# A change to a kernel

A Trainium2 kernel in raw Bass. Each change is traced through the code before it is run; then its result is given, and at the end why.

## The inputs

From the reference program:

~~~python
kernel_name = 'mk_macaron_d4_jaxref_r8_a52e1c'
~~~

The reference program's inputs, by name, type and shape:

~~~text
L0_attn_x: float32 [8, 256, 128]
L0_attn_w_qkv: float32 [128, 384]
L0_attn_w_out: float32 [128, 128]
L0_ffn_wqkv: float32 [2, 128, 1536]
L0_ffn_q_scale: float32 [2, 64]
L0_ffn_k_scale: float32 [2, 64]
L0_ffn_wo: float32 [2, 512, 128]
L0_ffn_ln_g: float32 [2, 128]
L0_ffn_ln_b: float32 [2, 128]
L0_ffn_w1: float32 [2, 128, 682]
L0_ffn_b1: float32 [2, 682]
L0_ffn_w2: float32 [2, 341, 128]
L0_ffn_b2: float32 [2, 128]
L1_attn_w_qkv: float32 [128, 384]
L1_attn_b_qkv: float32 [384]
L1_attn_w_out: float32 [128, 128]
L1_attn_b_out: float32 [128]
L1_ffn_W_fc: float32 [512, 128]
L1_ffn_W_proj: float32 [128, 512]
L2_attn_random_phases: float32 [128]
L2_attn_W_mag: float32 [128, 128]
L2_attn_b_mag: float32 [128]
L2_attn_W_q: float32 [128, 128]
L2_attn_b_q: float32 [128]
L2_attn_ln_g: float32 [512]
L2_attn_ln_b: float32 [512]
L2_attn_W1: float32 [256, 512]
L2_attn_b1: float32 [256]
L2_attn_W2: float32 [128, 256]
L2_attn_b2: float32 [128]
L2_ffn_W: float32 [128, 128]
L2_ffn_b: float32 [128]
L2_ffn_V_r: float32 [128, 32]
L2_ffn_C: float32 [128, 32]
L3_attn_gamma: float32 [128]
L3_attn_w_qkva: float32 [384, 128]
L3_ffn_ln1_g: float32 [128]
L3_ffn_ln1_b: float32 [128]
L3_ffn_ln2_g: float32 [128]
L3_ffn_ln2_b: float32 [128]
L3_ffn_mha_wq: float32 [2, 128, 16, 8]
L3_ffn_mha_bq: float32 [2, 16, 8]
L3_ffn_mha_wk: float32 [2, 128, 16, 8]
L3_ffn_mha_bk: float32 [2, 16, 8]
L3_ffn_mha_wv: float32 [2, 128, 16, 8]
L3_ffn_mha_bv: float32 [2, 16, 8]
L3_ffn_mha_wo: float32 [2, 16, 8, 128]
L3_ffn_mha_bo: float32 [2, 128]
L3_ffn_mha_rw: float32 [128, 2]
L3_ffn_mha_rb: float32 [2]
L3_ffn_ffn_rw: float32 [128, 8]
L3_ffn_ffn_rb: float32 [8]
L3_ffn_fw1: float32 [8, 128, 256]
L3_ffn_fw2: float32 [8, 256, 128]
~~~

## The kernel

This version passes the check below. Parts that the changes do not touch are left out, as marked.

~~~python
from contextlib import ExitStack
import numpy as np
import concourse.bass as bass
from concourse import mybir
F32 = mybir.dt.float32
BF16 = mybir.dt.bfloat16
ALU = mybir.AluOpType
ACT = mybir.ActivationFunctionType
AXX = mybir.AxisListType.X
P = 128
BATCH, SEQ = 8, 256
TOKENS = BATCH * SEQ
CHUNK = 512
NCHUNK = TOKENS // CHUNK
PER = CHUNK // SEQ
BANK = 512
BANKS = 8
MASKED = -3.0e38
DEPTH, L0_HEADS, L0_DIM, WINDOW = 2, 8, 64, 64
INNER = L0_HEADS * L0_DIM
HID = int(P * 4 * 2 / 3)
HID_BLOCKS = [(i, min(P, HID - i)) for i in range(0, HID, P)]
SPIKE_HID, SPIKE_STEPS, BETA = 4 * P, 5, 0.9
HEADS, KD = 16, P // 16
M_EXPERTS, EXPERTS, TOP_K, FF = 2, 8, 2, 2 * P
RANK = 32
class Token:
    def __init__(self, stage):
        self.stage, self.waited_for, self.sem, self.value = stage, False, None, None
class Queue:
    def __init__(self, program, name):
        self.program, self.name, self.items, self.last, self.held = program, name, [], None, []
    def __call__(self, method, *args, w=(), **kw):
        token = Token(self.program.stage)
        waits = [t for t in list(w) + self.held if t is not None]
        self.held = []
        for t in waits:
            t.waited_for = True
        self.items.append((method, args, kw, waits, token))
        self.last = token
        return token
    def dma(self, out, in_, sem, w=()):
        token = Token(None)
        sem.value += 16
        token.waited_for, token.sem, token.value = True, sem.sem, sem.value
        waits = [t for t in w if t is not None]
        for t in waits:
            t.waited_for = True
        self.items.append((None, (out, in_), {}, waits, token))
        return token
    def count(self, sems):
        reached = {}
        for _, _, _, _, t in self.items:
            if t.waited_for and t.sem is None:
                key = (self.name, t.stage)
                if key not in sems:
                    sems[key] = self.program.sem(f"{self.name}_stage{t.stage}")
                reached[key] = reached.get(key, 0) + 1
                t.sem, t.value = sems[key], reached[key]
    def emit(self, eng):
        passed = {}
        for method, args, kw, waits, token in self.items:
# ... lines 63 to 66 left out
            if method is None:
                eng.dma_start(*args).then_inc(token.sem, 16)
            else:
                done = method(*args, **kw)
                if token.waited_for:
                    done.then_inc(token.sem, 1)
class Counter:
    def __init__(self, sem):
        self.sem, self.value = sem, 0
class Program:
    def __init__(self, nc, ctx):
        self.nc, self.ctx, self.stage = nc, ctx, 0
        self.pe, self.act, self.dve, self.pool, self.sp = (
            Queue(self, n) for n in ("tensor", "scalar", "vector", "gpsimd", "sync"))
        self.engines = [self.pe, self.act, self.dve, self.pool]
    def sem(self, name):
        return self.ctx.enter_context(self.nc.semaphore(name))
    def counter(self, name):
        return Counter(self.sem(name))
    def sbuf(self, name, shape, dtype=F32):
        return self.ctx.enter_context(self.nc.sbuf_tensor(name, shape, dtype))
    def next_stage(self):
        last = [q.last for q in self.engines if q.last is not None]
        for q in self.engines:
            q.held = q.held + last
        self.stage += 1
class Arena:
    def __init__(self, whole, columns):
        self.whole, self.columns, self.used = whole, columns, 0
    def reset(self):
        self.used = 0
    def take(self, columns, rows=P):
        at = self.used
        self.used += columns
        assert self.used <= self.columns, (self.used, self.columns)
        return self.whole[0:rows, at:at + columns]
    def take_bf16(self, columns, rows=P):
        return self.take((columns + 1) // 2, rows).bitcast(BF16)
def packed(parts):
    at, out = 0, {}
    for name, columns in parts:
        out[name] = (at, columns)
        at += columns
    return out, at
COLUMNS = ([f"L0_{n}{l}" for l in range(DEPTH) for n in ("qs", "qsr", "ks", "ksr", "lg", "lb", "b2")]
# ... lines 112 to 116 left out
COL = {n: i for i, n in enumerate(COLUMNS)}
ROUTE = M_EXPERTS + EXPERTS
CONST, CONST_N = packed([("ident", P), ("center", P), ("mean", P), ("causal_q", P), ("causal_k", P),
# ... lines 120 to 123 left out
TILEROW_N = 4 * P
ROWS, ROWS_N = packed([("ones", SEQ)] + [(f"{x}{a}", P) for a in ("L1_0", "L3_0", "L3_1") for x in "qkv"])
PARTS = 3
SLOTS = ((0, 0), (1, 0), (2, 0), (0, 1), (1, 1), (0, 2))
STACK = 96
W, W_N = {}, {}
for _l in range(DEPTH):
    W[f"L0f{_l}"], W_N[f"L0f{_l}"] = packed([("qkv", 3 * INNER), ("rot", 2 * INNER), ("wo", INNER),
                                             ("w1", 2 * HID), ("w2", len(HID_BLOCKS) * P)])
W["L0a"], W_N["L0a"] = packed([("qT", P), ("kT", P), ("vT", P), ("out", P)])
# ... lines 134 to 140 left out
def program(nc, ins, out, stages=tuple(range(12))):
    with ExitStack() as ctx:
        pr = Program(nc, ctx)
        pe, act, dve, pool, sp = pr.pe, pr.act, pr.dve, pr.pool, pr.sp
        T, V, S, G = nc.tensor, nc.vector, nc.scalar, nc.gpsimd
        pool_queue = pool
        def pool(method, *args, w=(), **kw):
            return pool_queue(method, *args, w=list(w) + [pool_queue.last], **kw)
        X = pr.sbuf("residual", [P, TOKENS])
# ... lines 150 to 160 left out
        fold = pr.sbuf("folded", [P, 10 * P])
        probs = pr.sbuf("probs", [P, 16 * BATCH])
        ARENA = 21150
        arena = Arena(pr.sbuf("arena", [P, ARENA]), ARENA)
        ps = ctx.enter_context(nc.psum_tensor("ps", [P, BANKS, BANK], F32))
        bank_free = [None] * BANKS
        def K(name):
            at, n = CONST[name]
            return const[:, at:at + n]
        def C(name):
            return cols[:, COL[name]:COL[name] + 1]
        def R(name):
            at, n = ROWS[name]
            return rows[0:1, at:at + n]
        def wp(group, name):
            at, n = W[group][name]
            return wt[group][:, at:at + n]
        def mm(o, lhsT, rhs, start=True, stop=True, w=()):
            return pe(T.matmul, o, lhsT, rhs, start=start, stop=stop, skip_group_check=True, w=w)
        def seqs(ap, n=PER):
            return ap.rearrange("p (b s) -> p b s", b=n)
        def table(ap, n=PER):
            return ap.unsqueeze(1).to_broadcast([ap.shape[0], n, SEQ])
        loads = {}
        def load(name, dst, src):
            loads[name] = sp.dma(dst, src, pr.counter(f"loaded_{name}"))
# ... lines 187 to 201 left out
        def layernorm(src, dst, eps, ready, scale=None, shift=None, work=None):
# ... lines 203 to 205 left out
            for c in range(NCHUNK):
                cs = slice(c * CHUNK, (c + 1) * CHUNK)
                a = 2 * c
                before = ready[c] if isinstance(ready[c], list) else [ready[c]]
                m = mm(ps[:, a, :], K("center"), src[:, cs], w=[bank_free[a], loads["const"]] + before)
                squared.append(act(S.activation, sq[:, cs], ps[:, a, :], ACT.Square, w=[m]))
                centred.append(act(S.activation, xc[:, cs], ps[:, a, :], ACT.Copy))
                bank_free[a] = centred[-1]
            for c in range(NCHUNK):
# ... lines 215 to 233 left out
        def start_stage():
            pr.next_stage()
            arena.reset()
        x_ready = [loads["x"]] * NCHUNK
        class Steps:
            def __init__(self):
                self.later = []
            def after(self, steps, fn):
                self.later.append([steps, fn])
            def tick(self):
                for x in self.later:
                    x[0] -= 1
                due = [x[1] for x in self.later if x[0] <= 0]
                self.later = [x for x in self.later if x[0] > 0]
                for fn in due:
                    fn()
            def flush(self):
                while self.later:
                    self.tick()
        class Attention(Steps):
            def __init__(self, heads, dim, scale, q1, k1, masks_q, masks_k, o_heads, banks2):
# ... lines 255 to 260 left out
                self.split = [arena.take_bf16(SEQ, 96) for _ in range(2)]
                self.rest = arena.take(SEQ, 32)
                self.mid = arena.take_bf16(SEQ, 32)
                self.pt = [arena.take(self.at_once * BANK) for _ in range(2)]
# ... lines 265 to 269 left out
                self.zeroed = [dve(V.memset, s, 0.0) for s in self.split]
                self.turn, self.later = 0, []
                self.raw, self.raw_read = [arena.take(BANK)] * 2, None
                bank_free[6] = dve(V.memset, ps[:, 6, :], 0.0, w=[bank_free[6]])
            def pass1(self, n, q, k, ready):
                i, H = n % 2, self.heads
                mx = self.mx[i].rearrange("p (t h) -> p t h", t=2)
                ks, nk = self.q1
                n0 = SEQ if not self.masks_q else P
                found = []
                def scores(h):
                    bank = h % 2
                    m = mm(ps[:, bank, 0:n0], q(h)[:, 0:P], k(h)[:, 0:n0], stop=not self.masks_q,
                           w=[bank_free[bank]] + ready)
                    if self.masks_q:
                        mm(ps[:, bank, 0:P], ident_b[:], self.masks_q[0], start=False)
                    m = mm(ps[:, bank, n0:n0 + nk], q(h)[:, P:SEQ], k(h)[:, ks:ks + nk], stop=not self.masks_q)
                    if self.masks_q:
                        mk = self.masks_q[1]
                        m = mm(ps[:, bank, n0 + nk - mk.shape[1]:n0 + nk], ident_b[:], mk, start=False)
                    free = self.max_read[i] if h == 0 else None
                    if n0 == nk:
                        m = dve(V.tensor_reduce, mx[:, :, h:h + 1], ps[:, bank, 0:2 * nk].rearrange("p (t s) -> p t s", t=2),
                                AXX, ALU.max, w=[m, free])
                    else:
                        dve(V.tensor_reduce, mx[:, 0, h:h + 1], ps[:, bank, 0:n0], AXX, ALU.max, w=[m, free])
                        m = dve(V.tensor_reduce, mx[:, 1, h:h + 1], ps[:, bank, n0:n0 + nk], AXX, ALU.max)
                    bank_free[bank] = m
                    found.append(m)
                    self.tick()
                def split():
# ... lines 301 to 303 left out
                    self.max_read[i] = tr
                    src, s, r1 = ps[0:H, 7, 0:SEQ], self.split[i], self.rest[0:H, :]
                    hi = dve(V.tensor_copy, s[0:H, :], src, w=[tr, self.split_read[i], self.zeroed[i]])
                    a = dve(V.tensor_tensor, r1, src, s[0:H, :], ALU.subtract, w=[hi, self.lo_done])
# ... lines 308 to 311 left out
                    self.split_done[i] = self.lo_done
                return [lambda h=h: scores(h) for h in range(H)] + [lambda: self.after(1, split)]
            def pass2(self, n, q, k, v, ready, finish):
                i, H, G = n % 2, self.heads, self.at_once
                (i0, n0), (i1, n1) = self.k1
                def group(h0):
# ... lines 318 to 338 left out
                    for bank in banks:
                        bank_free[bank] = e
                    self.after(2, lambda: self.weigh(n, h0, u, pt, e, v, finish))
                    self.tick()
                return [lambda h=h: group(h) for h in range(0, H, G)]
            def weigh(self, n, h0, u, pt, e, v, finish):
                (i0, n0), (i1, n1) = self.k1
# ... lines 346 to 351 left out
                if h % 8 == 7:
                    r = h // 8
                    self.unit_read(n, o)
                    copied = act(S.activation, self.raw[r], ps[:, 6, :], ACT.Copy, w=[o, self.raw_read])
                    bank_free[6] = copied
                    self.after(2, lambda: self.turn_back(n, r, copied, finish))
            def turn_back(self, n, r, copied, finish):
                for a in range(4):
# ... lines 360 to 365 left out
                rinv = self.rinv[r][:, 0:16]
                inv = dve(V.reciprocal, rinv, rows32[:, :, self.dim:self.dim + 1].rearrange("p a d -> p (a d)"), w=[tr])
                factor = self.factor(n)
                if factor is not None:
                    inv = dve(V.tensor_scalar, rinv, rinv, factor, None, ALU.mult, w=[inv])
                ctxv = self.ctx[k].rearrange("p (t q) -> p t q", t=2)[:, :, r * 64:(r + 1) * 64]
                c = dve(V.tensor_tensor, ctxv.rearrange("p t (a d) -> p t a d", d=self.dim),
                        rows32[:, :, 0:self.dim].rearrange("p (t a) d -> p t a d", t=2),
                        rinv.rearrange("p (t a) -> p t a", t=2).unsqueeze(3).to_broadcast([P, 2, 8, self.dim]),
                        ALU.mult, w=[inv, self.ctx_read[k]])
                bank_free[7] = c
                if r == 1:
                    self.after(2, lambda: self.turn_again(n, k, c, finish))
            def turn_again(self, n, k, c, finish):
                for t in range(2):
                    tr = pe(T.transpose, ps[:, 7, t * P:(t + 1) * P], self.ctx[k][:, t * P:(t + 1) * P], K("ident"), w=[c, bank_free[7]])
                self.ctx_read[k] = tr
                finish(tr)
        def interleave(*lists):
            total = max(len(x) for x in lists)
            at = [0] * len(lists)
            for i in range(total):
                for j, x in enumerate(lists):
                    while at[j] < len(x) and at[j] * total < (i + 1) * len(x):
                        x[at[j]]()
                        at[j] += 1
        def run_units(count, prepare, first, second, att):
            for n in range(count + 2):
                interleave(prepare(n) if n < count else [],
                           first(n - 1) if 0 <= n - 1 < count else [],
                           second(n - 2) if 0 <= n - 2 < count else [])
            att.flush()
        def l0_layer(l, last, x_in):
            start_stage()
            w0 = f"L0f{l}"
            ready = [loads[w0], loads["cols"], loads["const"], loads["tilerow"]]
            H = arena.take(TOKENS)
            oT = [arena.take(4 * SEQ).rearrange("p (j s) -> p j s", j=4) for _ in range(2)]
            tabs = [arena.take(2 * SEQ) for _ in range(2)]
            qk = [arena.take(8 * SEQ).rearrange("p (j s) -> p j s", j=8) for _ in range(2)]
            prod = [arena.take(2 * SEQ) for _ in range(2)]
            sqs = arena.take(8 * SEQ).rearrange("p (j s) -> p j s", j=8)
            rn, rn_rest = arena.take(SEQ), arena.take(SEQ)
            rn_part = [arena.take_bf16(SEQ) for _ in range(3)]
            rq = [arena.take(2 * L0_HEADS).rearrange("p (t h) -> p t h", t=2) for _ in range(2)]
            va = [arena.take(2 * INNER).rearrange("p (t c) -> p t c", t=2) for _ in range(2)]
            S0, S1 = P, 3 * WINDOW
            prob = [arena.take(S0 + S1) for _ in range(3)]
            diag = [arena.take(2 * P) for _ in range(2)]
            probT = [arena.take(S0 + S1) for _ in range(4)]
            stat = [arena.take(6) for _ in range(4)]
            prob_sum = [arena.take(2) for _ in range(4)]
            steps = Steps()
            for bank in (2, 3):
                bank_free[bank] = dve(V.memset, ps[:, bank, :], 0.0, w=[bank_free[bank]])
            for tab, at, tname, cname in ((0, 0, "cos_q", "qs"), (0, 1, "sin_q", "qsr"), (1, 0, "cos_k", "ks"), (1, 1, "sin_k", "ksr")):
                tab_ready = dve(V.tensor_scalar, tabs[tab][:, at * SEQ:(at + 1) * SEQ], K(tname), C(f"L0_{cname}{l}"), None,
                                ALU.mult, w=[loads["cols"], loads["const"]])
            def shifted(src, dst, ready_c, cs):
                lower = act(S.activation, dst[0:64, cs], src[0:64, cs], ACT.Copy, w=[ready_c])
                dv, sv = seqs(dst[64:P, cs]), seqs(src[64:P, cs])
                dve(V.memset, dv[:, :, 0:1], 0.0)
                return [lower, dve(V.tensor_copy, dv[:, :, 1:SEQ], sv[:, :, 0:SEQ - 1], w=[ready_c])]
            h_done = [shifted(X0, H, x_in[c], slice(c * CHUNK, (c + 1) * CHUNK)) for c in range(NCHUNK)]
            normed, v_done = [None] * BATCH, [None] * BATCH
            qk_read, va_read, sq_read, prod_read, rn_read = [None] * 2, [None] * 2, [None], [None] * 2, [None]
            rq_done, rq_read, rn_split, rn_part_read = [None] * 2, [None] * 2, [None], [None]
            o_read, x1 = [None] * 2, [None] * BATCH
            prob_read, diag_read, probT_read = [None] * 3, [None] * 2, [None] * 4
            def prepare(b):
                i, bs = b % 2, slice(b * SEQ, (b + 1) * SEQ)
                Q, squares, placed = qk[i], [], []
                def block(j):
                    bank, k = 4 + j % 2, j % 2
                    mm(ps[:, bank, 0:SEQ], wp(w0, "qkv")[:, j * P:(j + 1) * P], H[:, bs],
                       w=[bank_free[bank]] + h_done[b // PER] + ready)
                    m = mm(ps[:, bank, SEQ:2 * SEQ], wp(w0, "rot")[:, j * P:(j + 1) * P], H[:, bs])
                    sq = act(S.activation, sqs[:, j, :], ps[:, bank, 0:SEQ], ACT.Square, w=[m, sq_read[0]])
                    squares.append(sq)
                    pd = dve(V.tensor_tensor, prod[k], ps[:, bank, :], tabs[j // 4], ALU.mult,
                             w=[sq, prod_read[k], tab_ready])
                    bank_free[bank] = pd
                    prod_read[k] = pool(G.tensor_tensor, Q[:, j, :], prod[k][:, 0:SEQ], prod[k][:, SEQ:2 * SEQ], ALU.add,
                                        w=[pd, qk_read[i]])
                    placed.append(prod_read[k])
                def norms():
                    for j in range(8):
                        g = j % 4
                        m = mm(ps[32 * g:32 * g + 32, 7, 0:SEQ], K("normsel")[:, j * 32:(j + 1) * 32], sqs[:, j, :], start=j < 4, stop=j >= 4,
                               w=[squares[-1], bank_free[7]])
                    sq_read[0] = m
                    root = act(S.activation, rn, ps[:, 7, 0:SEQ], ACT.Sqrt, bias=C("zero"), w=[m, rn_read[0], rn_split[0]])
                    bank_free[7] = root
                    clipped = dve(V.tensor_scalar, rn, rn, 1e-12, None, ALU.max, w=[root])
                    inverse.append(dve(V.reciprocal, rn, rn, w=[clipped]))
                    hi = dve(V.tensor_copy, rn_part[0], rn, w=[inverse[0]])
                    rest = dve(V.scalar_tensor_tensor, rn_rest, rn_part[0], C("past_hi"), rn, ALU.mult, ALU.add, w=[hi])
                    mid = dve(V.tensor_copy, rn_part[1], rn_rest, w=[rest])
                    rn_split[0] = dve(V.scalar_tensor_tensor, rn_part[2], rn_part[1], C("past_mid"), rn_rest, ALU.mult, ALU.add,
                                      w=[mid, rn_part_read[0]])
                    splits.append(rn_split[0])
                inverse, splits = [], []
                def columns():
                    for t in range(2):
                        tr = pe(T.transpose, ps[:, 7, t * P:(t + 1) * P], rn[:, t * P:(t + 1) * P], K("ident"), w=[inverse[0], bank_free[7]])
                    rn_read[0] = tr
                    rq_done[i] = dve(V.tensor_copy, rq[i].rearrange("p t (g e) -> p t g e", g=4),
                                     ps[:, 7, 0:SEQ].rearrange("p (t g r) -> p t g r", t=2, g=4)[:, :, :, 0:2], w=[tr, rq_read[i]])
                    bank_free[7] = rq_done[i]
                def spread(j):
                    for x in range(2):
                        m = mm(ps[:, 7, x * SEQ:(x + 1) * SEQ], headsel[:, j - 4 + x, :], rn_part[2],
                               w=[bank_free[7], splits[0], headsel_done])
                    rn_part_read[0] = m
                    normed[b] = dve(V.tensor_tensor, Q[:, j:j + 2, :], Q[:, j:j + 2, :],
                                    ps[:, 7, :].rearrange("p (x s) -> p x s", x=2), ALU.mult, w=[m, placed[j + 1]])
                    bank_free[7] = normed[b]
                def values(t):
                    tok = slice(b * SEQ + t * P, b * SEQ + (t + 1) * P)
                    bank = 4 + t
                    m = mm(ps[:, bank, :], H[:, tok], wp(w0, "qkv")[:, 2 * INNER:3 * INNER], w=[bank_free[bank]])
                    v_done[b] = act(S.activation, va[i][:, t, :], ps[:, bank, :], ACT.Copy, w=[m, va_read[i]])
                    bank_free[bank] = v_done[b]
                return ([lambda j=j: block(j) for j in range(8)] + [norms] + [lambda t=t: values(t) for t in range(2)]
                        + [columns] + [lambda j=j: spread(j) for j in (4, 6)])
            def attend(b):
                i = b % 2
                def scores(h):
                    bank, r, c, u, d, st = h % 2, L0_DIM * (h % 2), h // 2, h % 3, h % 2, stat[h % 4]
                    q, k = qk[i][r:r + L0_DIM, c, :], qk[i][r:r + L0_DIM, 4 + c, :]
                    mm(ps[:, bank, 0:S0], q[:, 0:P], k[:, 0:P], stop=False, w=[bank_free[bank], normed[b]])
                    m0 = mm(ps[:, bank, 0:S0], ident_b[:], local_q1[:, WINDOW:], start=False)
                    mm(ps[:, bank, S0:S0 + S1], q[:, P:SEQ], k[:, WINDOW:SEQ], stop=False)
                    m1 = mm(ps[:, bank, S0:S0 + S1], ident_b[:], local_q1, start=False)
                    top, bias, total, inv = st[:, 0:2], st[:, 2:4], prob_sum[h % 4], st[:, 4:6]
                    dve(V.tensor_reduce, top[:, 0:1], ps[:, bank, 0:S0], AXX, ALU.max, w=[m1])
                    t1 = dve(V.tensor_reduce, top[:, 1:2], ps[:, bank, S0:S0 + S1], AXX, ALU.max)
                    shift = dve(V.scalar_tensor_tensor, bias, top, -1.0, rq[i][:, :, h], ALU.mult, ALU.mult, w=[t1, rq_done[i]])
                    for t, (at, n) in enumerate(((0, S0), (S0, S1))):
                        e = act(S.activation, prob[u][:, at:at + n], ps[:, bank, at:at + n], ACT.Exp, bias=bias[:, t:t + 1],
                                scale=rq[i][:, t, h:h + 1], accum_out=total[:, t:t + 1], w=[shift, prob_read[u]])
                    bank_free[bank] = e
                    rv = dve(V.reciprocal, inv, total, w=[e])
                    for t in range(2):
                        dg = dve(V.tensor_scalar, diag[d][:, t * P:(t + 1) * P], K("ident"), inv[:, t:t + 1], None, ALU.mult,
                                 w=[rv, diag_read[d]])
                    if h == L0_HEADS - 1:
                        rq_read[i], qk_read[i] = e, m1
                    steps.after(2, lambda: turn(h, u, d, dg))
                    steps.tick()
                def turn(h, u, d, dg):
                    bank, w_ = 2 + h % 2, h % 4
                    mm(ps[:, bank, 0:P], prob[u][:, 0:P], diag[d][:, 0:P], w=[bank_free[bank], dg])
                    mm(ps[:, bank, P:2 * P], prob[u][:, S0 + WINDOW:S0 + S1], diag[d][:, P:2 * P])
                    m = mm(ps[WINDOW:P, bank, 2 * P:2 * P + WINDOW], prob[u][:, S0:S0 + WINDOW], diag[d][:, P:P + WINDOW])
                    prob_read[u] = diag_read[d] = m
                    cp = act(S.activation, probT[w_], ps[:, bank, 0:S0 + S1], ACT.Copy, w=[m, probT_read[w_]])
                    bank_free[bank] = cp
                    if h % 2 == 1:
                        steps.after(2, lambda: weigh(h - 1, cp))
                def weigh(h0, cp):
                    for part in range(3):
                        for h in (h0, h0 + 1):
                            r, pt = L0_DIM * (h % 2), probT[h % 4]
                            out_ = ps[r:r + L0_DIM, 6, :]
                            v0, v1 = (va[i][:, t, h * L0_DIM:(h + 1) * L0_DIM] for t in range(2))
                            if part == 0:
                                mm(out_[:, 0:P], v0, pt[:, 0:P], w=[bank_free[6], cp, v_done[b]])
                            elif part == 1:
                                mm(out_[:, P:2 * P], v1, pt[:, P:2 * P], stop=False)
                            else:
                                o = mm(out_[:, P:P + WINDOW], v0[WINDOW:P], pt[WINDOW:P, 2 * P:2 * P + WINDOW], start=False)
                            probT_read[h % 4] = o if part == 2 else None
                    k, j = b % 2, h0 // 2
                    copied = act(S.activation, oT[k][:, j, :], ps[:, 6, 0:SEQ], ACT.Copy, w=[o, o_read[k]])
                    bank_free[6] = copied
                    if j == 3:
                        va_read[i] = o
                        steps.after(2, lambda: project(copied))
                def project(copied):
                    k = b % 2
                    for jj in range(4):
                        y = mm(ps[:, 7, 0:SEQ], wp(w0, "wo")[:, jj * P:(jj + 1) * P], oT[k][:, jj, :], start=jj == 0,
                               stop=jj == 3, w=[bank_free[7], copied])
                    o_read[k] = y
                    bs = slice(b * SEQ, (b + 1) * SEQ)
                    x1[b] = dve(V.tensor_tensor, X0[:, bs], X0[:, bs], ps[:, 7, 0:SEQ], ALU.add, w=[y])
                    bank_free[7] = x1[b]
                return [lambda h=h: scores(h) for h in range(L0_HEADS)]
            for n in range(BATCH + 1):
                interleave(prepare(n) if n < BATCH else [], attend(n - 1) if n else [])
            steps.flush()
            x1 = [x1[PER * c + PER - 1] for c in range(NCHUNK)]
            start_stage()
            H2 = arena.take(TOKENS)
            N2 = arena.take(TOKENS)
            work = (arena.take(TOKENS), arena.take(TOKENS))
            g = [arena.take(CHUNK) for _ in range(2)]
            hh = [arena.take(3 * CHUNK) for _ in range(2)]
            h_done = [shifted(X0, H2, x1[c], slice(c * CHUNK, (c + 1) * CHUNK)) for c in range(NCHUNK)]
            n_done = layernorm(H2, N2, "eps5", h_done, f"L0_lg{l}", f"L0_lb{l}", work)
            out_done = []
            g_read, hh_read = [None, None], [None, None]
            for c in range(NCHUNK):
                cs = slice(c * CHUNK, (c + 1) * CHUNK)
                k = c % 2
                for j, (at, n) in enumerate(HID_BLOCKS):
                    a, gb = 2 * (j % 2), 2 * (j % 2) + 1
                    u = j % 2
                    pa = mm(ps[0:n, a, :], wp(w0, "w1")[:, at:at + n], N2[:, cs], w=[bank_free[a], n_done[c], loads[w0]])
                    pg = mm(ps[0:n, gb, :], wp(w0, "w1")[:, HID + at:HID + at + n], N2[:, cs], w=[bank_free[gb]])
                    ge = act(S.activation, g[u][0:n, :], ps[0:n, gb, :], ACT.Gelu,
                             bias=C(f"L0_b1{l}_{3 + j}")[0:n, :], w=[pg, g_read[u]])
                    bank_free[gb] = ge
                    pr_ = dve(V.scalar_tensor_tensor, hh[k][0:n, j * CHUNK:(j + 1) * CHUNK], ps[0:n, a, :],
                              C(f"L0_b1{l}_{j}")[0:n, :], g[u][0:n, :], ALU.add, ALU.mult, w=[ge, pa, hh_read[k]])
                    bank_free[a] = pr_
                    g_read[u] = pr_
                ob = 4 + c % 2
                for j, (at, n) in enumerate(HID_BLOCKS):
                    y = mm(ps[:, ob, :], wp(w0, "w2")[0:n, j * P:(j + 1) * P], hh[k][0:n, j * CHUNK:(j + 1) * CHUNK],
                           start=j == 0, stop=j == 2, w=[bank_free[ob], pr_])
                hh_read[k] = y
                xx = dve(V.scalar_tensor_tensor, X0[:, cs], ps[:, ob, :], C(f"L0_b2{l}"), X0[:, cs], ALU.add, ALU.add, w=[y])
                bank_free[ob] = xx
                if last:
                    xx = dve(V.scalar_tensor_tensor, X[:, cs], X0[:, cs], 0.5, X[:, cs], ALU.mult, ALU.add, w=[xx])
                out_done.append(xx)
            return out_done
        def l0_ffn(x_ready):
            start_stage()
            done = layernorm(X, X0, "eps5", x_ready, work=(arena.take(TOKENS), arena.take(TOKENS)))
            for l in range(DEPTH):
                done = l0_layer(l, l == DEPTH - 1, done)
            return done
        def l0_attn(x_ready):
# ... lines 602 to 605 left out
            for i, (wn, dn) in enumerate(spec):
                bk = 0 if i < 4 else 1
                m = mm(ps[:, bk, (i % 4) * P:(i % 4 + 1) * P], wp("L0a", wn), DFT[dn],
                       w=[bank_free[bk], loads["L0a"], loads["const"]])
            for i, dn in enumerate(("idft1", "idft2")):
                m = mm(ps[:, 1, (2 + i) * P:(3 + i) * P], K(dn), wp("L0a", "out"))
            e0 = act(S.activation, fold[:, 0:BANK], ps[:, 0, :], ACT.Copy, w=[m])
            folded = act(S.activation, fold[:, BANK:2 * BANK], ps[:, 1, :], ACT.Copy)
            bank_free[0] = bank_free[1] = folded
            k1, kv, cum, t2 = (arena.take(TOKENS) for _ in range(4))
            keep = arena.take(TOKENS)
            kp = dve(V.memset, keep, 1.0)
            kp = dve(V.memset, seqs(keep, BATCH)[:, :, 0:1], 0.0, w=[kp])
            out = []
            for c in range(NCHUNK):
                cs = slice(c * CHUNK, (c + 1) * CHUNK)
                prj = []
                for i in range(6):
                    b = i if i < 4 else i + 0
                    prj.append(mm(ps[:, b, :], fold[:, i * P:(i + 1) * P], h[:, cs],
                                  w=[bank_free[b], done[c], folded]))
                c1 = act(S.activation, k1[:, cs], ps[:, 0, :], ACT.Copy, w=[prj[0]])
                c2 = act(S.activation, t2[:, cs], ps[:, 1, :], ACT.Copy, w=[prj[1]])
                bank_free[0], bank_free[1] = c1, c2
                a1 = dve(V.tensor_tensor, k1[:, cs], k1[:, cs], ps[:, 2, :], ALU.mult, w=[c1, prj[2]])
# ... lines 631 to 644 left out
        DFT = {"dft_k1": K("dft_k1"), "dft_k2": K("dft_k2"), "dft_v2": K("dft_v2"), "dft_v1": K("dft_v1")}
        def l1_ffn(x_ready):
# ... lines 647 to 653 left out
            for c in range(NCHUNK):
# ... lines 655 to 668 left out
                rl_read[k] = yy
                d = act(S.activation, y[:, cs], ps[:, ob, :], ACT.Copy, w=[yy])
                bank_free[ob] = d
                d = dve(V.tensor_scalar, mem[:, cs], y[:, cs], -1.0, None, ALU.mult, w=[d])
# ... lines 673 to 679 left out
        scratch = nc.dram_tensor("scratch", (3, 2, PARTS, P, SEQ), BF16, kind="Internal").ap()
        written = [pr.counter(f"parts_written{i}") for i in range(3)]
        stacked = [pr.counter(f"stack_loaded{i}") for i in range(3)]
        class SmallHeads:
            def __init__(self, group, name, members, h, h_ready, masks_q, masks_k, finish, free_after, buffer2, factor):
# ... lines 685 to 688 left out
                self.q, self.k = [t[0:STACK, 0] for t in stacks], [t[0:STACK, 1] for t in stacks]
                self.cleared = [pool(G.memset, whole[i][0:STACK, :], 0.0, w=free_after if i == 2 else []) for i in range(3)]
                self.parts = [arena.take_bf16(2 * PARTS * SEQ).rearrange("p (x a s) -> p x a s", x=2, a=PARTS) for _ in range(1)]
                self.rest = arena.take(2 * SEQ)
                self.va = [arena.take(2 * HEADS * (KD + 1)).rearrange("p (t h d) -> p t h d", t=2, h=HEADS) for _ in range(3)]
                for v in self.va:
                    self.ones = dve(V.memset, v[:, :, :, KD:KD + 1], 1.0)
                self.att = Attention(HEADS, KD, float(1.0 / np.sqrt(np.float32(KD))), (0, SEQ),
                                     ((0, SEQ), (P, P) if masks_q else (0, SEQ)), masks_q, masks_k, 8, ((2, 3), (4, 5)))
                self.att.factor, self.att.unit_read = factor, self.unit_read
                self.loaded, self.v_done = [None] * 3, [None] * 3
                self.stack_read, self.parts_written, self.rest_read = [None] * 3, [None] * 2, None
            def unit_read(self, n, o):
                self.stack_read[n % 3] = o
            def prepare(self, n):
                b, m, i, k = n // self.members, n % self.members, n % 3, 0
                bs, ms = slice(b * SEQ, (b + 1) * SEQ), slice(m * P, (m + 1) * P)
                g, tag, ready = self.group, f"{self.name}_{m}", [self.h_ready[b // PER], loads[self.group], loads["rows"]]
                parts, rest = self.parts[k], self.rest
                both = lambda ap: ap.rearrange("p (x s) -> p x s", x=2)
                def qk():
                    for x, xn in enumerate("qk"):
                        o = ps[:, 7, x * SEQ:(x + 1) * SEQ]
                        mm(o, wp(g, "w" + xn)[:, ms], self.h[:, bs], stop=False, w=[bank_free[7]] + ready)
                        mp_ = mm(o, R(xn + tag), R("ones"), start=False)
                    hi = act(S.activation, parts[:, :, 0, :], both(ps[:, 7, :]), ACT.Copy, w=[mp_, self.parts_written[k]])
                    r1 = dve(V.tensor_tensor, both(rest), both(ps[:, 7, :]), parts[:, :, 0, :], ALU.subtract,
                             w=[hi, self.rest_read])
                    bank_free[7] = r1
                    mid = act(S.activation, parts[:, :, 1, :], both(rest), ACT.Copy, w=[r1])
                    lo = pool(G.tensor_tensor, parts[:, :, 2, :], both(rest), parts[:, :, 1, :], ALU.subtract, w=[mid])
                    self.rest_read = lo
                    out_ = sp.dma(scratch[i].rearrange("x a p s -> p (x a) s"), parts.rearrange("p x a s -> p (x a) s"),
                                  written[i], w=[lo, self.loaded[i]])
                    self.parts_written[k] = out_
                    rows_ = scratch[i].rearrange("x a (r h) s -> x (a r) h s", h=HEADS)
                    for x, st in enumerate((self.q[i], self.k[i])):
                        s0 = 0
                        while s0 < len(SLOTS):
                            a0, s1 = SLOTS[s0][x], s0 + 1
                            while s1 < len(SLOTS) and SLOTS[s1][x] == a0 + s1 - s0:
                                s1 += 1
                            self.loaded[i] = sp.dma(st[KD * s0:KD * s1], rows_[x, KD * a0:KD * (a0 + s1 - s0)], stacked[i],
                                                    w=[out_, self.stack_read[i], self.cleared[i]])
                            s0 = s1
                def values():
                    for t in range(2):
                        o = ps[:, 7, t * P:(t + 1) * P]
                        mm(o, self.h[:, b * SEQ + t * P:b * SEQ + (t + 1) * P], wp(g, "wv")[:, ms], stop=False, w=[bank_free[7]])
                        mv = mm(o, R("ones")[:, 0:P], R("v" + tag), start=False)
                    self.v_done[i] = act(S.activation, self.va[i][:, :, :, 0:KD],
                                         ps[:, 7, 0:2 * P].rearrange("p (t h d) -> p t h d", t=2, d=KD), ACT.Copy,
                                         w=[mv, self.stack_read[i], self.ones])
                    bank_free[7] = self.v_done[i]
                return [qk, values]
            def run(self):
                at = self.att
                run_units(BATCH * self.members, self.prepare,
                          lambda n: at.pass1(n, lambda h: self.q[n % 3][:, h, :], lambda h: self.k[n % 3][:, h, :],
                                             [self.loaded[n % 3]]),
                          lambda n: at.pass2(n, lambda h: self.q[n % 3][:, h, :], lambda h: self.k[n % 3][:, h, :],
                                             lambda kt, h: self.va[n % 3][:, kt, h, :], [self.v_done[n % 3]],
                                             lambda tr: self.finish(n, tr)), at)
        def l1_attn(x_ready):
            start_stage()
# ... lines 754 to 756 left out
            ctxT = [arena.take(SEQ) for _ in range(2)]
            out, ct_read = [None] * BATCH, [None, None]
            def finish(b, tr):
                k = b % 2
                cp = act(S.activation, ctxT[k], ps[:, 7, 0:SEQ], ACT.Copy, w=[tr, ct_read[k]])
                bank_free[7] = cp
                def project(cp):
                    y = mm(ps[:, 7, 0:SEQ], wp("L1a", "wo"), ctxT[k], w=[cp, bank_free[7]])
                    ct_read[k] = y
                    bs = slice(b * SEQ, (b + 1) * SEQ)
                    out[b] = dve(V.scalar_tensor_tensor, X[:, bs], ps[:, 7, 0:SEQ], C("L1_bo"), X[:, bs],
                                 ALU.add, ALU.add, w=[y])
                    bank_free[7] = out[b]
                small.att.after(2, lambda: project(cp))
            small = SmallHeads("L1a", "L1", 1, h, done, (causal_q, causal_q), (causal_k, causal_k), finish, done, buffer2,
                               lambda n: None)
            small.run()
            return [out[PER * c + PER - 1] for c in range(NCHUNK)]
        def l2_ffn(x_ready):
# ... lines 776 to 778 left out
            wf = fold[:, 8 * P:9 * P]
            f = act(S.activation, wf, ps[:, 7, 0:P], ACT.Copy, w=[m])
            half_b = arena.take(1)
            hb = act(S.mul, half_b, C("L2_b"), 0.5, w=[loads["cols"]])
# ... lines 783 to 795 left out
        TWO_PI = 6.283185307179586
        HI = float(np.float32(6.28125))
        MIDP = float(np.float32(TWO_PI - HI))
        LOP = float(np.float32(TWO_PI - HI - MIDP))
        MAGIC = 12582912.0
        PI = float(np.nextafter(np.float32(np.pi), np.float32(0)))
# ... lines 802 to 814 left out
        def l2_attn(x_ready):
# ... lines 816 to 845 left out
            TT = V.tensor_tensor
# ... lines 847 to 906 left out
        def l3_attn(x_ready):
# ... lines 908 to 917 left out
            for c in range(NCHUNK):
# ... lines 919 to 929 left out
                sg = act(S.activation, a_[:, cs], ps[:, k + 2, :], ACT.Sigmoid, w=[m])
                e1 = act(S.activation, kv[:, cs], ps[:, k + 1, :], ACT.Copy)
                bank_free[k + 2] = bank_free[k + 1] = e1
                z = pool(G.memset, seqs(a_[:, cs])[:, :, 0:1], 0.0, w=[sg])
# ... lines 934 to 938 left out
        def softmax_small(lg, e, ready, small):
            v = lg.rearrange("p (b e) -> p b e", e=e)
            mx, = (small,)
            a = dve(V.tensor_reduce, mx, v, AXX, ALU.max, w=ready)
            a = dve(V.tensor_tensor, v, v, mx.unsqueeze(2).to_broadcast([P, BATCH, e]), ALU.subtract, w=[a])
            a = act(S.activation, lg, lg, ACT.Exp, w=[a])
            a = dve(V.tensor_reduce, mx, v, AXX, ALU.add, w=[a])
            a = dve(V.reciprocal, mx, mx, w=[a])
            return dve(V.tensor_tensor, v, v, mx.unsqueeze(2).to_broadcast([P, BATCH, e]), ALU.mult, w=[a])
        def route(n_, lo, e, lg, ready, rep, mean, small):
            a = dve(V.tensor_reduce, mean, seqs(n_, BATCH), AXX, ALU.add, w=ready)
            a = dve(V.tensor_scalar, mean, mean, 1.0 / SEQ, None, ALU.mult, w=[a])
            r = dve(V.tensor_copy, rep[:, 0:e, :], wp("L3m", "rw")[:, lo:lo + e].unsqueeze(2).to_broadcast([P, e, P]),
                    w=ready + [loads["L3m"]])
            for i in range(e):
                m = mm(ps[:, 7, i * BATCH:(i + 1) * BATCH], rep[:, i, :], mean, w=[bank_free[7], a, r])
            v = lg.rearrange("p (b e) -> p b e", e=e)
            d = dve(V.tensor_tensor, v, ps[:, 7, 0:e * BATCH].rearrange("p (e b) -> p b e", e=e),
                    wp("L3m", "rb")[:, lo:lo + e].unsqueeze(1).to_broadcast([P, BATCH, e]), ALU.add, w=[m])
            bank_free[7] = d
            return softmax_small(lg, e, [d], small)
        def l3_ffn(x_ready):
# ... lines 961 to 967 left out
            rep = buffer2[:, 0:EXPERTS * P].rearrange("p (e c) -> p e c", e=EXPERTS)
            mean, small, bop = (arena.take(BATCH) for _ in range(3))
            mp = probs[:, 0:M_EXPERTS * BATCH]
            mp_done = route(n1, 0, M_EXPERTS, mp, done, rep, mean, small)
            mpv = mp.rearrange("p (b e) -> p b e", e=M_EXPERTS)
            a = dve(V.tensor_scalar, bop, mpv[:, :, 0:1].rearrange("p b e -> p (b e)"), C("bo0"), None, ALU.mult, w=[mp_done])
            bop_done = dve(V.scalar_tensor_tensor, bop, mpv[:, :, 1:2].rearrange("p b e -> p (b e)"), C("bo1"), bop,
                           ALU.mult, ALU.add, w=[a])
            out, ct_read, ct_done = [None] * BATCH, [None], [None, None]
            def finish(n, tr):
                b, m = n // M_EXPERTS, n % M_EXPERTS
                cp = act(S.activation, ctxT[m], ps[:, 7, 0:SEQ], ACT.Copy, w=[tr, ct_read[0]])
                ct_done[m] = bank_free[7] = cp
                def project():
                    for j in range(M_EXPERTS):
                        y = mm(ps[:, 7, 0:SEQ], wp("L3m", "wo")[:, j * P:(j + 1) * P], ctxT[j], start=j == 0,
                               stop=j == M_EXPERTS - 1, w=[bank_free[7]] + ct_done)
                    ct_read[0] = y
                    bs = slice(b * SEQ, (b + 1) * SEQ)
                    out[b] = dve(V.scalar_tensor_tensor, X0[:, bs], ps[:, 7, 0:SEQ], bop[:, b:b + 1], X0[:, bs],
                                 ALU.add, ALU.add, w=[y, bop_done])
                    bank_free[7] = out[b]
# ... lines 990 to 1040 left out
                def down(e, g):
                    u = e % 2
                    for f in range(2):
                        m = mm(ps[:, ob, :], wp("L3e", "fw2")[:, (2 * e + f) * P:(2 * e + f + 1) * P], hb[u][:, f, :],
                               start=(e == 0 and f == 0), stop=(e == EXPERTS - 1 and f == 1), w=[g, bank_free[ob]])
                    hb_read[u] = m
                    return m
# ... lines 1048 to 1067 left out
            def _(eng):
                sp.emit(eng)
                for c in range(NCHUNK):
                    cs = slice(c * CHUNK, (c + 1) * CHUNK)
                    eng.wait_ge(x_ready[c].sem, x_ready[c].value)
                    eng.dma_start(out[:, cs], X[:, cs]).then_inc(stored, 16)
                eng.wait_ge(stored, 16 * NCHUNK)
                for t in loads.values():
                    eng.wait_ge(t.sem, t.value)
            @block.tensor
            def _(eng):
                pe.emit(eng)
            @block.scalar
            def _(eng):
                act.emit(eng)
            @block.vector
            def _(eng):
                dve.emit(eng)
            @block.gpsimd
            def _(eng):
                pool_queue.emit(eng)
# ... lines 1089 to 1145 left out
def layout(a):
# ... lines 1147 to 1151 left out
    for l in range(DEPTH):
        qs, ks = a["L0_ffn_q_scale"][l], a["L0_ffn_k_scale"][l]
        col[f"L0_qs{l}"], col[f"L0_qsr{l}"] = np.tile(qs, 2), np.tile(qs[rot], 2)
        col[f"L0_ks{l}"], col[f"L0_ksr{l}"] = np.tile(ks, 2), np.tile(ks[rot], 2)
# ... lines 1156 to 1171 left out
    def by_feature(w_):
        return w_.reshape(-1, HEADS, KD).transpose(0, 2, 1).reshape(-1, P)
# ... lines 1174 to 1219 left out
def kernel(**inputs):
    import concourse.bacc as bacc
    from concourse.bass_utils import run_bass_kernel_spmd
    nc = bacc.Bacc("TRN2", target_bir_lowering=False, num_devices=1)
    arrays = layout(inputs)
    ins = {n: nc.dram_tensor(f"in_{n}", v.shape, F32, kind="ExternalInput").ap() for n, v in arrays.items()}
    out = nc.dram_tensor("out", (P, TOKENS), F32, kind="ExternalOutput").ap()
    program(nc, ins, out)
    r = run_bass_kernel_spmd(nc, [{f"in_{n}": v for n, v in arrays.items()}], core_ids=[0])
    return r.results[0]["out"].T.reshape(BATCH, SEQ, P)
~~~

## The check

Each version is built for the chip and then run in the instruction-level simulator with its race detector on. The run must end, and the outputs must be finite and agree with the reference within bounds. A version can fail by a data race, a semaphore race, a deadlock, NaN or inf, wrong values, a read of memory that it has not written, or a refusal by the build. The simulator fills memory that was never written with NaN and refuses most reads of bytes that still belong to an earlier tile.

## Change 1, to the kernel above

~~~diff
--- before.py
+++ after.py
@@ -402,13 +402,13 @@
             H = arena.take(TOKENS)
             oT = [arena.take(4 * SEQ).rearrange("p (j s) -> p j s", j=4) for _ in range(2)]
             tabs = [arena.take(2 * SEQ) for _ in range(2)]
-            qk = [arena.take(8 * SEQ).rearrange("p (j s) -> p j s", j=8) for _ in range(2)]
+            qk = [arena.take(8 * SEQ).rearrange("p (j s) -> p j s", j=8) for _ in range(3)]
             prod = [arena.take(2 * SEQ) for _ in range(2)]
             sqs = arena.take(8 * SEQ).rearrange("p (j s) -> p j s", j=8)
             rn, rn_rest = arena.take(SEQ), arena.take(SEQ)
             rn_part = [arena.take_bf16(SEQ) for _ in range(3)]
             rq = [arena.take(2 * L0_HEADS).rearrange("p (t h) -> p t h", t=2) for _ in range(2)]
-            va = [arena.take(2 * INNER).rearrange("p (t c) -> p t c", t=2) for _ in range(2)]
+            va = [arena.take(2 * INNER).rearrange("p (t c) -> p t c", t=2) for _ in range(3)]
             S0, S1 = P, 3 * WINDOW
             prob = [arena.take(S0 + S1) for _ in range(3)]
             diag = [arena.take(2 * P) for _ in range(2)]
@@ -428,13 +428,13 @@
                 return [lower, dve(V.tensor_copy, dv[:, :, 1:SEQ], sv[:, :, 0:SEQ - 1], w=[ready_c])]
             h_done = [shifted(X0, H, x_in[c], slice(c * CHUNK, (c + 1) * CHUNK)) for c in range(NCHUNK)]
             normed, v_done = [None] * BATCH, [None] * BATCH
-            qk_read, va_read, sq_read, prod_read, rn_read = [None] * 2, [None] * 2, [None], [None] * 2, [None]
+            qk_read, va_read, sq_read, prod_read, rn_read = [None] * 3, [None] * 3, [None], [None] * 2, [None]
             rq_done, rq_read, rn_split, rn_part_read = [None] * 2, [None] * 2, [None], [None]
             o_read, x1 = [None] * 2, [None] * BATCH
             prob_read, diag_read, probT_read = [None] * 3, [None] * 2, [None] * 4
             def prepare(b):
                 i, bs = b % 2, slice(b * SEQ, (b + 1) * SEQ)
-                Q, squares, placed = qk[i], [], []
+                Q, squares, placed = qk[b % 3], [], []
                 def block(j):
                     bank, k = 4 + j % 2, j % 2
                     mm(ps[:, bank, 0:SEQ], wp(w0, "qkv")[:, j * P:(j + 1) * P], H[:, bs],
@@ -446,7 +446,7 @@
                              w=[sq, prod_read[k], tab_ready])
                     bank_free[bank] = pd
                     prod_read[k] = pool(G.tensor_tensor, Q[:, j, :], prod[k][:, 0:SEQ], prod[k][:, SEQ:2 * SEQ], ALU.add,
-                                        w=[pd, qk_read[i]])
+                                        w=[pd, qk_read[b % 3]])
                     placed.append(prod_read[k])
                 def norms():
                     for j in range(8):
@@ -484,15 +484,15 @@
                     tok = slice(b * SEQ + t * P, b * SEQ + (t + 1) * P)
                     bank = 4 + t
                     m = mm(ps[:, bank, :], H[:, tok], wp(w0, "qkv")[:, 2 * INNER:3 * INNER], w=[bank_free[bank]])
-                    v_done[b] = act(S.activation, va[i][:, t, :], ps[:, bank, :], ACT.Copy, w=[m, va_read[i]])
+                    v_done[b] = act(S.activation, va[b % 3][:, t, :], ps[:, bank, :], ACT.Copy, w=[m, va_read[b % 3]])
                     bank_free[bank] = v_done[b]
-                return ([lambda j=j: block(j) for j in range(8)] + [norms] + [lambda t=t: values(t) for t in range(2)]
-                        + [columns] + [lambda j=j: spread(j) for j in (4, 6)])
+                return ([lambda j=j: block(j) for j in range(8)] + [norms],
+                        [lambda t=t: values(t) for t in range(2)] + [columns] + [lambda j=j: spread(j) for j in (4, 6)])
             def attend(b):
                 i = b % 2
                 def scores(h):
                     bank, r, c, u, d, st = h % 2, L0_DIM * (h % 2), h // 2, h % 3, h % 2, stat[h % 4]
-                    q, k = qk[i][r:r + L0_DIM, c, :], qk[i][r:r + L0_DIM, 4 + c, :]
+                    q, k = qk[b % 3][r:r + L0_DIM, c, :], qk[b % 3][r:r + L0_DIM, 4 + c, :]
                     mm(ps[:, bank, 0:S0], q[:, 0:P], k[:, 0:P], stop=False, w=[bank_free[bank], normed[b]])
                     m0 = mm(ps[:, bank, 0:S0], ident_b[:], local_q1[:, WINDOW:], start=False)
                     mm(ps[:, bank, S0:S0 + S1], q[:, P:SEQ], k[:, WINDOW:SEQ], stop=False)
@@ -510,7 +510,7 @@
                         dg = dve(V.tensor_scalar, diag[d][:, t * P:(t + 1) * P], K("ident"), inv[:, t:t + 1], None, ALU.mult,
                                  w=[rv, diag_read[d]])
                     if h == L0_HEADS - 1:
-                        rq_read[i], qk_read[i] = e, m1
+                        rq_read[i], qk_read[b % 3] = e, m1
                     steps.after(2, lambda: turn(h, u, d, dg))
                     steps.tick()
                 def turn(h, u, d, dg):
@@ -528,7 +528,7 @@
                         for h in (h0, h0 + 1):
                             r, pt = L0_DIM * (h % 2), probT[h % 4]
                             out_ = ps[r:r + L0_DIM, 6, :]
-                            v0, v1 = (va[i][:, t, h * L0_DIM:(h + 1) * L0_DIM] for t in range(2))
+                            v0, v1 = (va[b % 3][:, t, h * L0_DIM:(h + 1) * L0_DIM] for t in range(2))
                             if part == 0:
                                 mm(out_[:, 0:P], v0, pt[:, 0:P], w=[bank_free[6], cp, v_done[b]])
                             elif part == 1:
@@ -540,7 +540,7 @@
                     copied = act(S.activation, oT[k][:, j, :], ps[:, 6, 0:SEQ], ACT.Copy, w=[o, o_read[k]])
                     bank_free[6] = copied
                     if j == 3:
-                        va_read[i] = o
+                        va_read[b % 3] = o
                         steps.after(2, lambda: project(copied))
                 def project(copied):
                     k = b % 2
@@ -552,8 +552,11 @@
                     x1[b] = dve(V.tensor_tensor, X0[:, bs], X0[:, bs], ps[:, 7, 0:SEQ], ALU.add, w=[y])
                     bank_free[7] = x1[b]
                 return [lambda h=h: scores(h) for h in range(L0_HEADS)]
-            for n in range(BATCH + 1):
-                interleave(prepare(n) if n < BATCH else [], attend(n - 1) if n else [])
+            rest = []
+            for n in range(BATCH + 2):
+                blocks, later = prepare(n) if n < BATCH else ([], [])
+                interleave(rest, blocks, attend(n - 2) if n >= 2 else [])
+                rest = later
             steps.flush()
             x1 = [x1[PER * c + PER - 1] for c in range(NCHUNK)]
             start_stage()
~~~

### Trace

1. The diff, hunk by hunk.
- Hunk 1: `qk` and `va` go from 2 slots to 3 in the arena (2048 and 1024 columns per slot).
- Hunk 2: `qk_read`, `va_read` become length 3.
- Hunks 2–3: `Q = qk[b % 3]`; the pool add waits for `qk_read[b % 3]`. `i = b % 2` stays for `rq`.
- Hunk 4: `values` writes `va[b % 3]`; `prepare` returns two lists, 9 items (blocks, norms) and 5 items (values 0 and 1, columns, spread 4 and 6).
- Hunks 4–7: `attend` reads `qk[b % 3]`, `va[b % 3]` and records their readers under `b % 3`.
- Hunk 8: the driver runs `BATCH + 2` trips with `interleave(rest, blocks, attend(n - 2))`. Banks 4, 5 and 7 see a new order.

2. Space. The columns in the order of the takes: H 2048, oT 2048 (4096), tabs 1024 (5120), qk 6144 (11264), prod 1024 (12288), sqs 2048 (14336), rn and rn_rest 512 (14848), rn_part 3·128 (15232), rq 32 (15264), va 3072 (18336), prob 960 (19296), diag 512 (19808), probT 1280 (21088), stat 24 (21112), prob_sum 8 (21120). `ARENA = 21150`, so `assert self.used <= self.columns` holds with 30 columns, 120 bytes per partition, to spare. The arena tensor itself does not grow.

3. The trips by hand. In a middle trip the lists have 5, 9 and 8 items and `total` is 9. The test `at[j] * total < (i + 1) * len(x)` gives rest items at i = 0, 1, 3, 5, 7; block j at i = j and norms at i = 8; scores(h) at i = h. Trip 0 is blocks(0) and norms(0) alone. Trip 1 is rest(0) with blocks(1). Trip 8 has rest(7) and attend(6), `total` 8. Trip 9 has only attend(7), since `later` was `[]` in trip 8. Each of the eight batches gets blocks, rest and attend once.

4. `qk` slots. Trip 5: blocks(5) write slot 2, spread(4) updates slot 1, attend(3) reads slot 0. Could block(5) overwrite slot 2 while attend(2) reads it? attend(2) ran in trip 4 and set `rq_read[i], qk_read[b % 3] = e, m1` at h = 7, before trip 5 is traced. m1 is the last score matmul, and PE matmuls complete in program order, so `qk_read[2]` covers every reader. For b = 0, 1, 2 the entries are None and the slots are fresh.

5. Does attend find its operands? normed(b) is set by spread(6) at i = 7 of trip b+1, and attend(b) starts in trip b+2 with `w=[bank_free[bank], normed[b]]`. The q half is not touched by spread, but spread(6) waits for `placed[7]`, and the wrapper `pool` chains each add to its predecessor, so all eight blocks have landed.

6. `va` slots. The final read is in `weigh`, which is deferred. For attend(b-3), scores(7) sits in trip b-1; turn(7) comes at the tick of scores(0) in trip b, weigh(6) at the tick of scores(2) in trip b, where `va_read[b % 3] = o` is set. values(b) is traced at i = 0 of trip b+1, hence after it. For b = 3: attend(0)'s last weigh is in trip 3, values(3) in trip 4. The write waits on the right token. Reads wait for `v_done[b]`, whose second-half token on strict-FIFO ACT follows the first half.

7. `rq` kept two slots: is that enough? columns(b) runs at i = 3 of trip b+1 and writes slot b%2. The previous reader, attend(b-2), ran in trip b and set `rq_read[i]` there. During trip b+1 attend(b-1) reads the other slot. `rq_done[i]` of b is set in trip b+1; in trip b+2 columns(b+1) changes only the other entry. Two slots suffice.

8. The single buffers `rn`, `rn_part[2]`, `sqs` now live across a trip boundary. norms(n) overwrites `rn` at i = 8; columns(n-1) read it at i = 3 and set `rn_read[0]`, which `root` waits for. spread(n-1) reads `rn_part[2]` at i = 5 and 7, sets `rn_part_read[0]`, and the `rn_split[0]` write waits for it. `inverse` and `splits` are fresh lists for each prepare, so columns(n-1) uses norms(n-1)'s tokens. `sqs` for blocks(n) waits for `sq_read[0]`, set by norms(n-1) at the end of the trip before. In trip 8 no norms exist to clash.

9. Banks 4 and 5. At i = 0, values(0) of n-1 uses bank 4 and sets `bank_free[4] = v_done[b]`; block(0) then waits for it. At i = 1, bank 5 goes the same way; block(2) waits for block(0)'s `pd`. Each function issues its matmuls without another tick between, so no group is split by a foreign start. values lists no weight load or H wait, but blocks(n-1) earlier on PE waited for `h_done[b // PER] + ready`.

10. Bank 7. Order in a trip: columns, project (tick of scores(4)), spread(4), spread(6), norms. Each starts with `bank_free[7]` and leaves its own reader there. No accumulation group stays open: norms' j < 4 starts fall in distinct quadrants and close within the function; project closes with `stop=jj == 3`. The has_written clears therefore hit no open sum.

11. Names and deferred work. `rest` inside `norms` is assigned there and stays local; the driver's `rest` is never read by a closure. `turn`, `weigh` and `project` close over their own b, h and still see eight ticks per attend, so `prob`, `diag`, `probT`, `oT` keep their rotation. After trip 9, `steps.flush()` sets x1[7] before x1 is regrouped.

12. Can a cycle arise? Every wait names a token already traced, and each queue emits in trace order, so the dependencies are acyclic. Operand shapes and engines are as before. Parts of `emit` and `layernorm` are left out; nothing here leans on a new behaviour of theirs.

13. Weighing. No fault found. The tightest place is the arena, 21120 of 21150. The riskiest new access is values(b) into `va[b % 3]` against the delayed weigh of attend(b-3), closed by `w=[m, va_read[b % 3]]`, with that entry set a trip earlier. The forecast is that the version passes with unchanged values.

Verdict before the run: it passes the check (chance of passing: 95 in 100).

### Result

The version passed the check.

## Why change 1 passed

A near version failed with a data race:

~~~text
RaceCondition: Single-core race (core 0)
WRITE(arena) without proper synchronization with prior op READ(arena) which is PE instruction #775, but this WRITE is only synchronized with PE instructions through #770.
Prior Instruction I-1520 :  PE Matmult out=[dt.float32@ps_set+3072:[[4096, 64], [1, 128]]] in=[dt.float32@arena_set+18784:[[21150, 128], [1, 128]], dt.float32@arena_set+16544:[[21150, 128], [1, 64]]] start_tensor_calc=True stop_tensor_calc=True tile_size=(128, 64) tile_position=(0, 0) 
[cut]
~~~

From that version to this one:

~~~diff
--- before.py
+++ after.py
@@ -409,5 +409,5 @@
             rn_part = [arena.take_bf16(SEQ) for _ in range(3)]
             rq = [arena.take(2 * L0_HEADS).rearrange("p (t h) -> p t h", t=2) for _ in range(2)]
-            va = [arena.take(2 * INNER).rearrange("p (t c) -> p t c", t=2) for _ in range(2)]
+            va = [arena.take(2 * INNER).rearrange("p (t c) -> p t c", t=2) for _ in range(3)]
             S0, S1 = P, 3 * WINDOW
             prob = [arena.take(S0 + S1) for _ in range(3)]
@@ -429,5 +429,5 @@
             h_done = [shifted(X0, H, x_in[c], slice(c * CHUNK, (c + 1) * CHUNK)) for c in range(NCHUNK)]
             normed, v_done = [None] * BATCH, [None] * BATCH
-            qk_read, va_read, sq_read, prod_read, rn_read = [None] * 3, [None] * 2, [None], [None] * 2, [None]
+            qk_read, va_read, sq_read, prod_read, rn_read = [None] * 3, [None] * 3, [None], [None] * 2, [None]
             rq_done, rq_read, rn_split, rn_part_read = [None] * 2, [None] * 2, [None], [None]
             o_read, x1 = [None] * 2, [None] * BATCH
@@ -485,5 +485,5 @@
                     bank = 4 + t
                     m = mm(ps[:, bank, :], H[:, tok], wp(w0, "qkv")[:, 2 * INNER:3 * INNER], w=[bank_free[bank]])
-                    v_done[b] = act(S.activation, va[i][:, t, :], ps[:, bank, :], ACT.Copy, w=[m, va_read[i]])
+                    v_done[b] = act(S.activation, va[b % 3][:, t, :], ps[:, bank, :], ACT.Copy, w=[m, va_read[b % 3]])
                     bank_free[bank] = v_done[b]
                 return ([lambda j=j: block(j) for j in range(8)] + [norms],
@@ -529,5 +529,5 @@
                             r, pt = L0_DIM * (h % 2), probT[h % 4]
                             out_ = ps[r:r + L0_DIM, 6, :]
-                            v0, v1 = (va[i][:, t, h * L0_DIM:(h + 1) * L0_DIM] for t in range(2))
+                            v0, v1 = (va[b % 3][:, t, h * L0_DIM:(h + 1) * L0_DIM] for t in range(2))
                             if part == 0:
                                 mm(out_[:, 0:P], v0, pt[:, 0:P], w=[bank_free[6], cp, v_done[b]])
@@ -541,5 +541,5 @@
                     bank_free[6] = copied
                     if j == 3:
-                        va_read[i] = o
+                        va_read[b % 3] = o
                         steps.after(2, lambda: project(copied))
                 def project(copied):
~~~

The tightest place is the late read of `va`. `scores(7)` defers `turn(7)`, which defers `weigh(6)`, so batch c's last value reads are traced at `scores(2)` of the next trip, c + 3 (batch 7's in `steps.flush()`). `values(b)` is traced at i = 0 and 1 of trip b + 1.

With two slots, `values(b)` reuses batch b - 2's slot in the very trip that still holds its `weigh(4)` and `weigh(6)`. `values(b)` comes at i = 0 and 1, before `scores(2)`, where `weigh(6)` sets `va_read[i]`, so `va_read[i]` then names an older reader, or None for batches 2 and 3.

The message fits this. `ps_set+3072` is bank 6, columns 0 to 127, a part-0 matmul of `weigh`. In the near layout slot 1 starts at 16288, so 16544 is head 4, t = 0, and 18784 is `probT[0]`. The read is thus `weigh(4)`. The write is likely the ACT copy in `values(0)`; the message does not name its instruction or the batch. It is covered only through PE #770, and the read is #775.

With three slots, `values(b)` replaces batch b - 3, whose last `weigh` was traced in trip b. `va_read[b % 3] = o` is set before `w=[m, va_read[b % 3]]` is built. The rule comes from the code: a wait can name only a token already recorded. PE completing matmuls in program order, as the Trainium skill's TensorE page states, makes `o` cover both heads.

On a chip. No chip run of this version is shown, and a pass in the simulator leaves that open.

The trace in hindsight. The forecast was right. Step 6 decided it: the deferred `weigh` against `values(b)`, the pair behind the near version's race.

False in small parts:
- Step 5, "at i = 7 of trip b+1": for b = 7, trip 8 has `total` 8, and `spread(6)` falls at i = 6.
- Step 6, "traced at i = 0 of trip b+1": only `values(0)`; `values(1)` is at i = 1.
- Step 8, "`sqs` now live across a trip boundary": `sqs` does not, since blocks(n) write it and norms(n) reads it in the same trip.
- Step 10, "Order in a trip: columns, project (tick of scores(4)), spread(4)": in trip 8 `spread(4)` is at i = 4 ahead of attention, so it precedes `project`.

None breaks a wait. The pass settles the 21120-column fit and, in the simulator, the two-slot `rq`. The steps that say an instruction waits rest on the left-out lines of `emit`, which the change does not touch.

To carry over. When a software pipeline gains a stage, find the trip in which the deferred last reader of each rotating buffer is traced, and check that its token is recorded before the next writer of that slot builds its wait.
